# Two gated cross-attention layers followed by a routed top-two expert layer

A Trainium2 kernel in Tile, and a series of changes to it. Each change is traced through the code, then its result is given.

The kernel keeps the activations of four batches in `x` and runs two cross-attention layers, each with a gated addition back into `x`, and then a routed expert phase. `Steps` holds a list of functions per step; `st.run()` issues them in step order, and some of these functions call `st.spread` to place further functions on later steps. In the first layer `max0` finds row maxima of the scores with TensorE and VectorE, `exp0` runs ten steps behind it with ScalarE, and `av0` runs one step behind `exp0` and accumulates into the PSUM tile `av`. Scores and helper results pass through the PSUM pools `p_s`, `p_st` and `p_mm`, whose slots are reused once a tile's readers are done. The framework derives the semaphores from the reads and writes of each tile, and `route` finally writes a batch to `out` and sends its rows to `xs_d`.

## The inputs

The reference program's inputs, by name, type and shape:

~~~text
x: float32 [4, 512, 256]
ctx_2048: float32 [4, 512, 512]
g_xattn: float32 [2]
g_ffn: float32 [2]
L0_xattn_w_qkv: float32 [768, 256]
L0_xattn_w_proj: float32 [256, 256]
L0_xattn_b_proj: float32 [256]
L0_ffn_Win: float32 [256, 64]
L0_ffn_bin_: float32 [64]
L0_ffn_W1: float32 [64, 16]
L0_ffn_b1: float32 [64, 16]
L0_ffn_W2: float32 [64, 16]
L0_ffn_b2: float32 [64]
L0_ffn_Wout: float32 [64, 256]
L0_ffn_bout: float32 [256]
L1_xattn_Wq: float32 [256, 1024]
L1_xattn_Wkv: float32 [512, 2048]
L1_xattn_null_kv: float32 [2, 64]
L1_xattn_Wout: float32 [1024, 256]
L1_xattn_ln_scale: float32 [256]
L1_xattn_ln_bias: float32 [256]
L1_ffn_Wg: float32 [256, 8]
L1_ffn_bg: float32 [8]
L1_ffn_W1: float32 [8, 256, 1024]
L1_ffn_W2: float32 [8, 1024, 256]
L1_ffn_W3: float32 [8, 256, 1024]
~~~

## The kernel

This version passes the check below. Parts that the changes do not touch are left out, as marked.

~~~python
from contextlib import ExitStack
import concourse.bass as bass
import concourse.tile as tile
from concourse import mybir
from concourse.masks import make_identity
from concourse._compat import with_exitstack
FP = mybir.dt.float32
FR = mybir.dt.float32r
BF = mybir.dt.bfloat16
I32 = mybir.dt.int32
AF = mybir.ActivationFunctionType
ALU = mybir.AluOpType
AX = mybir.AxisListType
PSUM = bass.MemoryType.PSUM
DRAM = bass.MemoryType.DRAM
NOSYNC = mybir.DependencyInfo(mybir.DependencyClass.NoSync, mybir.DependencyReason.DATA)
B, N, D, C = 4, 512, 256, 512
NT = B * N
NTILE = NT // 128
QT = N // 128
H = 16
E = 8
XW = 257
NSLOT = (2 * NT - E) // 128 + E
SKEW = 2
STOP = "x4"
class Steps:
    def __init__(self):
        self.at = {}
    def add(self, step, fn):
        self.at.setdefault(step, []).append(fn)
    def spread(self, first, end, fns):
        for i, fn in enumerate(fns):
            self.add(first + i * (end - first) // len(fns), fn)
    def run(self):
        s = min(self.at)
        while s <= max(self.at):
            for fn in self.at.get(s, []):
                fn()
            s += 1
@with_exitstack
def tile_flamingo(ctx: ExitStack, tc: tile.TileContext, a: dict, out: bass.AP):
    nc = tc.nc
    def split(hi, lo, src, eng=None):
        (eng or nc.scalar.copy)(hi, src)
        nc.vector.tensor_tensor(lo, src, hi.bitcast(FP), ALU.subtract)
    def mm3(o, lh, ll, rh, rl, first=True, last=True):
        nc.tensor.matmul(o, lh, rh, start=first, stop=False)
        nc.tensor.matmul(o, lh, rl, start=False, stop=False)
        nc.tensor.matmul(o, ll, rh, start=False, stop=last)
    const = ctx.enter_context(tc.tile_pool(name="const", bufs=1))
    ident = const.tile([128, 128], FP, name="ident")
    make_identity(nc, ident)
    x = const.tile([128, NTILE, D], FP, name="x")
    for b in range(B):
        nc.sync.dma_start(
            x[:, b * QT : (b + 1) * QT, :],
            a["x"][b * N : (b + 1) * N, :].rearrange("(n p) d -> p n d", p=128),
        )
    gates = const.tile([128, 4], FP, name="gates")
    nc.scalar.dma_start(gates[:, 0:2], a["g_xattn"].partition_broadcast(128))
    nc.scalar.dma_start(gates[:, 2:4], a["g_ffn"].partition_broadcast(128))
    gt = const.tile([128, 4], FP, name="gt")
    nc.scalar.activation(gt, gates, AF.Tanh)
    stat = ctx.enter_context(tc.tile_pool(name="stat", bufs=4))
    def layernorm(dsts, srcs, eps):
        n = len(srcs)
        st = stat.tile([128, n, 6], FP, name="bnst")
        mv = stat.tile([128, n, 2], FP, name="bnmv")
        for i, src in enumerate(srcs):
            nc.vector.bn_stats(st[:, i], src)
            nc.vector.bn_aggr(mv[:, i], st[:, i])
        v = stat.tile([128, n], FP, name="bnv")
        y = stat.tile([128, n], FP, name="bny")
        t = stat.tile([128, n], FP, name="bnt")
        nc.vector.tensor_scalar(v, mv[:, :, 1], eps, None, ALU.add)
        rsqrt(y, v, t)
        for i, (dst, src) in enumerate(zip(dsts, srcs)):
            nc.vector.tensor_scalar(dst, src, mv[:, i, 0:1], y[:, i : i + 1], ALU.subtract, ALU.mult)
    def rsqrt(y, v, t):
        nc.vector.tensor_scalar(t.bitcast(I32), v.bitcast(I32), 1, None, ALU.logical_shift_right)
        nc.vector.tensor_scalar(y.bitcast(I32), t.bitcast(I32), -1.0, float(0x5F3759DF), ALU.mult, ALU.add)
        for _ in range(3):
            nc.vector.tensor_tensor(t, y, y, ALU.mult)
            nc.vector.tensor_tensor(t, t, v, ALU.mult)
            nc.vector.tensor_scalar(t, t, -0.5, 1.5, ALU.mult, ALU.add)
            nc.vector.tensor_tensor(y, y, t, ALU.mult)
    iota8 = const.tile([128, 8], FP, name="iota8")
    nc.gpsimd.iota(iota8, [[1, 8]], base=-8, channel_multiplier=0, allow_small_or_imprecise_dtypes=True)
    row8 = const.tile([128, 8], FP, name="row8")
    nc.gpsimd.iota(row8, [[NT, 8]], base=0, channel_multiplier=0, allow_small_or_imprecise_dtypes=True)
    tokid = const.tile([128, NTILE], I32, name="tokid")
    nc.gpsimd.iota(tokid, [[128, NTILE]], base=0, channel_multiplier=1)
    tri = const.tile([128, 128], BF, name="tri")
    nc.gpsimd.memset(tri, 1.0)
    nc.gpsimd.affine_select(tri, tri, [[1, 128]], ALU.is_gt, 0.0, base=0, channel_multiplier=-1)
    onesb = const.tile([128, 128], BF, name="onesb")
    nc.gpsimd.memset(onesb, 1.0)
    count = const.tile([128, 8], FP, name="count")
    nc.gpsimd.memset(count, 0.0)
    psum = ctx.enter_context(ExitStack())
    p_mm = psum.enter_context(tc.tile_pool(name="p_mm", bufs=2, space=PSUM))
    p_s = psum.enter_context(tc.tile_pool(name="p_s", bufs=3, space=PSUM))
    p_st = psum.enter_context(tc.tile_pool(name="p_st", bufs=2, space=PSUM))
    p_av = psum.enter_context(tc.tile_pool(name="p_av", bufs=1, space=PSUM))
    dram = ctx.enter_context(tc.tile_pool(name="dram", bufs=1, space=DRAM))
    pools = ctx.enter_context(ExitStack())
    nvb = const.tile([12, 128], BF, name="nvb")
    ndb = const.tile([12, 128], BF, name="ndb")
    with tc.tile_pool(name="nullp", bufs=1) as npool:
        nvf = npool.tile([12, 128], FP, name="nvf")
        nc.scalar.dma_start(nvf[:, 0:64], a["null_kv"][1].partition_broadcast(12))
        nc.scalar.dma_start(nvf[:, 64:128], a["null_kv"][1].partition_broadcast(12))
        nmask = npool.tile([12, 4, 128], FP, name="nmask")
        nc.scalar.dma_start(nmask, a["nmask"])
        nv3 = npool.tile([12, 3, 128], BF, name="nv3")
        nvr = npool.tile([12, 128], FP, name="nvr")
        nc.vector.tensor_copy(nv3[:, 0], nvf)
        nc.vector.tensor_tensor(nvr, nvf, nv3[:, 0], ALU.subtract)
        nc.vector.tensor_copy(nv3[:, 1], nvr)
        nc.vector.tensor_tensor(nv3[:, 2], nvr, nv3[:, 1], ALU.subtract)
        nvs = npool.tile([12, 3, 128], FP, name="nvs")
        nc.vector.tensor_tensor(nvs, nv3, nmask[:, 0:3], ALU.mult)
        nc.vector.tensor_tensor(nvr, nvs[:, 0], nvs[:, 1], ALU.add)
        nc.vector.tensor_tensor(nvb, nvr, nvs[:, 2], ALU.add)
        nc.vector.tensor_copy(ndb, nmask[:, 3])
    wbig = pools.enter_context(tc.tile_pool(name="wbig", bufs=1))
    work = pools.enter_context(tc.tile_pool(name="work", bufs=2))
    vpool = pools.enter_context(tc.tile_pool(name="vpool", bufs=2))
    av = p_av.tile([128, N], FP, name="av")
    nc.vector.memset(av, 0.0)
    scr = {}
    for b in range(B):
        scr["k0", b] = dram.tile([3, D, 2 * N], BF, name=f"k0_{b}")
        scr["q0", b] = dram.tile([3, D, N], BF, name=f"q0_{b}")
        scr["k1", b] = dram.tile([2, 1024, N], FP, name=f"k1_{b}")
        scr["q1", b] = dram.tile([2, 1024, N], FP, name=f"q1_{b}")
        scr["v1", b] = dram.tile([N, 1024], FP, name=f"v1_{b}")
    xs_d = dram.tile([8 * NT + 128, XW], FP, name="xs_d")
    def load_split(pool, src, k, n, tag):
        w = pool.tile([128, 2, k, n], FR, name=tag)
        for kk in range(k):
            for n0 in range(0, n, N):
                n1 = min(n, n0 + N)
                r = work.tile([128, N], FP, name="raw")
                nc.scalar.dma_start(r[:, : n1 - n0], src[kk * 128 : (kk + 1) * 128, n0:n1])
                split(w[:, 0, kk, n0:n1], w[:, 1, kk, n0:n1], r[:, : n1 - n0], nc.vector.tensor_copy)
        return w[:, 0], w[:, 1]
    def split3(dst, src, scale):
        n = src.shape[-1]
        r1 = work.tile([128, n], FP, name="r1")
        nc.scalar.activation(dst[:, 0, :], src, AF.Copy, scale=scale)
        nc.vector.scalar_tensor_tensor(r1, src, scale, dst[:, 0, :], ALU.mult, ALU.subtract)
        nc.vector.tensor_copy(dst[:, 1, :], r1)
        nc.vector.tensor_tensor(dst[:, 2, :], r1, dst[:, 1, :], ALU.subtract)
    QPART = [0, 0, 1, 1, 0, 2]
    KPART = [0, 1, 0, 1, 2, 0]
    box = {}
    def normT(b):
        def norm():
            xn = box["xn", b] = work.tile([128, QT, D], FP, name="xn", bufs=1)
            layernorm([xn[:, t] for t in range(QT)], [x[:, b * QT + t, :] for t in range(QT)], 1e-5)
        def tr(k):
            if k == 0:
                box["xnT", b] = work.tile([128, 2, 2, N], FR, name="xnT")
            xnT, xn = box["xnT", b], box["xn", b]
            pt = p_mm.tile([128, N], FP, name="mm")
            for t in range(QT):
                nc.tensor.transpose(pt[:, t * 128 : (t + 1) * 128], xn[:, t, k * 128 : (k + 1) * 128], ident)
            split(xnT[:, 0, k, :], xnT[:, 1, k, :], pt)
        return [norm, lambda: tr(0), lambda: tr(1)]
    wq0 = load_split(wbig, a["w_qkvT"], 2, 3 * D, "wA")
    def prep0(b):
        kscr, qscr = scr["k0", b], scr["q0", b]
        def loads():
            v0 = box["v0", b] = vpool.tile([128, 8, H, 17], FP, name="v")
            nc.gpsimd.memset(v0[:, :, :, 16:17], 1.0)
            for c in range(QT):
                nc.sync.dma_start(
                    v0[:, c, :, 0:16],
                    a["ctx"][b, c * 128 : (c + 1) * 128, D : 2 * D].rearrange("p (h d) -> p h d", h=H),
                )
        def ek(k):
            ekt = work.tile([128, N], FP, name="raw")
            nc.sync.dma_start(ekt, a["ctxT"][b, k * 128 : (k + 1) * 128, :])
            parts = work.tile([128, 3, N], BF, name="st2")
            split3(parts, ekt, 1.0)
            nc.gpsimd.dma_start(kscr[:, k * 128 : (k + 1) * 128, 0:N].rearrange("s p n -> p s n"), parts)
        def qk(w, m):
            xnT = box["xnT", b]
            ps = p_mm.tile([128, N], FP, name="mm")
            cols = slice(w * D + m * 128, w * D + (m + 1) * 128)
            for k in range(2):
                mm3(ps, wq0[0][:, k, cols], wq0[1][:, k, cols], xnT[:, 0, k, :], xnT[:, 1, k, :], k == 0, k == 1)
            parts = work.tile([128, 3, N], BF, name="st2")
            split3(parts, ps, 0.25 if w == 0 else 1.0)
            dst = (qscr if w == 0 else kscr)[:, m * 128 : (m + 1) * 128, (0 if w == 0 else N) :]
            nc.gpsimd.dma_start(dst.rearrange("s p n -> p s n"), parts)
        def vv(t):
            xnT = box["xnT", b]
            ps = p_mm.tile([128, D], FP, name="mm")
            tok = slice(t * 128, (t + 1) * 128)
            for k in range(2):
                mm3(ps, xnT[:, 0, k, tok], xnT[:, 1, k, tok], wq0[0][:, k, 2 * D :], wq0[1][:, k, 2 * D :], k == 0, k == 1)
            nc.scalar.copy(box["v0", b][:, QT + t, :, 0:16], ps.rearrange("p (h d) -> p h d", h=H))
# ... lines 206 to 213 left out
    with ExitStack() as kv:
        kvw = kv.enter_context(tc.tile_pool(name="kvw", bufs=1))
        kvx = kv.enter_context(tc.tile_pool(name="kvx", bufs=5))
        kvs = kv.enter_context(tc.tile_pool(name="kvs", bufs=2))
        wkv = kvw.tile([128, 2, 4, 2048], FR, name="wkv")
        cts = {}
        def ctx_part(b, k):
            r = kvs.tile([128, N], FP, name="ctr")
            nc.sync.dma_start(r, a["ctxT"][b, k * 128 : (k + 1) * 128, :])
            t = kvx.tile([128, 2, N], FR, name="ct")
            split(t[:, 0], t[:, 1], r)
            cts[b, k] = t
        z = kvs.tile([128, XW], FP, name="z", bufs=1)
        nc.gpsimd.memset(z, 0.0)
        nc.gpsimd.iota(z[:, D : D + 1].bitcast(I32), [[0, 1]], base=NT, channel_multiplier=1)
        def fill(i0, i1):
            nc.gpsimd.dma_start(
                xs_d[i0 * 128 : i1 * 128, :].rearrange("(n p) d -> p n d", p=128),
                z[:, None, :].to_broadcast([128, i1 - i0, XW]),
            )
        for k in range(4):
            ctx_part(0, k)
            for half in range(4):
                cols = slice(half * N, half * N + N)
                r = work.tile([128, N], FP, name="raw")
                nc.scalar.dma_start(r, a["Wkv"][k * 128 : (k + 1) * 128, cols])
                split(wkv[:, 0, k, cols], wkv[:, 1, k, cols], r, nc.vector.tensor_copy)
        for b in range(B):
            for m in range(8):
                ps = p_st.tile([128, N], FP, name="st")
# ... lines 244 to 247 left out
                st = kvs.tile([128, 2, N], FR, name="kst")
                split(st[:, 0], st[:, 1], ps)
                nc.sync.dma_start(scr["k1", b][:, cols, :].rearrange("s p n -> p s n"), st.bitcast(FP))
                at = (b * 8 + m) * 4
                fill(at, at + (4 if at < 8 * NT // 128 - 4 else 5))
            for t in range(QT):
                tok = slice(t * 128, (t + 1) * 128)
                for half in range(2):
                    ps = p_st.tile([128, N], FP, name="st")
# ... lines 257 to 260 left out
                    st = kvs.tile([128, N], FP, name="vst")
# ... lines 262 to 266 left out
    wp = pools.enter_context(tc.tile_pool(name="wsmall", bufs=1))
    opool = pools.enter_context(tc.tile_pool(name="ops", bufs=3))
    pp = pools.enter_context(tc.tile_pool(name="pp", bufs=12))
    otp = pools.enter_context(tc.tile_pool(name="ot", bufs=9))
    tmp = pools.enter_context(tc.tile_pool(name="tmp", bufs=2))
    def load(name, src, shape):
        t = wp.tile(shape, FP, name=name)
        nc.scalar.dma_start(t, src)
        return t
    wpr = load("wpr", a["w_projT"].rearrange("(k p) n -> p k n", p=128), [128, 2, D])
    winh, winl = load_split(wp, a["Win"], 2, 64, "win")
    rep = wp.tile([128, 8, 128], FR, name="rep")
    for k in range(2):
        r_ = work.tile([128, N], FP, name="raw")
        nc.scalar.dma_start(r_, a["rep"][:, k * N : (k + 1) * N])
        nc.vector.tensor_copy(rep[:, 4 * k : 4 * k + 4], r_.rearrange("p (i f) -> p i f", f=128))
    w2m = load("w2m", a["w2mask"], [128, 2, 32])
    w2c = load("w2c", a["W2c"], [128, 8])
    w2b = wp.tile([128, 8, 32], FP, name="w2b")
    for i in range(8):
        nc.vector.tensor_scalar(w2b[:, i], w2m[:, i // 4], w2c[:, i : i + 1], None, ALU.mult)
    def gated(name, src, gate):
        t = load(name, src.partition_broadcast(128), [128, D])
        nc.vector.tensor_scalar(t, t, gate, None, ALU.mult)
        return t
    bpr = gated("bpr", a["b_proj"], gt[:, 0:1])
    bou = gated("bou", a["bout"], gt[:, 2:3])
    gsc = gated("gsc", a["ln_scale"], gt[:, 1:2])
    gbi = gated("gbi", a["ln_bias"], gt[:, 1:2])
    bin_ = load("bin", a["bin_"], [64, 1])
    w1c = load("w1c", a["W1c"], [128, 8])
    b1c = load("b1c", a["b1c"], [128, 8])
    b2p = load("b2p", a["b2p"], [128, 1])
    wop = load("wop", a["Woutp"], [128, D])
    wo1 = load("wo1", a["Wout1"].rearrange("(k p) n -> p k n", p=128), [128, 8, D])
    wg = load("wg", a["Wg"].rearrange("(k p) n -> p k n", p=128), [128, 2, 8])
    bg = load("bg", a["bg"].partition_broadcast(128), [128, 8])
    ones64 = wp.tile([128, 64], FP, name="ones64")
    nc.gpsimd.memset(ones64, 1.0)
    nkb = wp.tile([128, 64], FP, name="nkb")
    nc.scalar.dma_start(nkb, a["null_kv"][0].partition_broadcast(128))
    def load_ops0(g):
        b, gg = divmod(g, 4)
        ops = box["ops", g] = opool.tile([98, 12 * N], BF, name="ops")
        qo = box["qo", g] = ops[:, 0 : 4 * N].rearrange("p (h n) -> p h n", h=4)
        ko = box["ko", g] = ops[:, 4 * N :].rearrange("p (h n) -> p h n", h=4)
        nc.gpsimd.memset(ko[96:98], 1.0)
        rows = slice(gg * 64, gg * 64 + 64)
        for i in range(6):
            nc.sync.dma_start(
                qo[i * 16 : i * 16 + 16], scr["q0", b][QPART[i], rows, :].rearrange("(h d) n -> d h n", d=16)
            )
            nc.sync.dma_start(
                ko[i * 16 : i * 16 + 16], scr["k0", b][KPART[i], rows, :].rearrange("(h d) n -> d h n", d=16)
            )
    def max0(g, c):
        qo, ko = box["qo", g], box["ko", g]
        if c == 0:
            box["m2", g] = tmp.tile([128, 4, QT, 2], FP, name="m2")
        m2 = box["m2", g]
        for i in range(4 * c, 4 * c + 4):
            h, t, j = i // 8, i // 2 % 4, i % 2
            ps = p_s.tile([128, N], FP, name="s")
            nc.tensor.matmul(
                ps, qo[0:96, h, t * 128 : (t + 1) * 128], ko[0:96, h, j * N : (j + 1) * N], start=True, stop=True
            )
            nc.vector.tensor_reduce(m2[:, h, t, j : j + 1], ps, AX.X, ALU.max)
        if c == 7:
            mx = tmp.tile([128, 16], FP, name="mx")
            nc.vector.tensor_reduce(mx, m2.rearrange("p h t j -> p (h t) j"), AX.X, ALU.max)
            mb = tmp.tile([128, 16], BF, name="mb")
            nc.vector.tensor_scalar(mb, mx, -1.0, None, ALU.mult)
            mn = tmp.tile([128, 32], FP, name="mn")
            nc.vector.tensor_copy(mn[:, 0:16], mb)
            nc.vector.scalar_tensor_tensor(mn[:, 16:32], mx, -1.0, mb, ALU.mult, ALU.subtract)
            mt = p_mm.tile([32, 128], FP, name="mm")
            nc.tensor.transpose(mt, mn, ident)
            mr = tmp.tile([32, 128], BF, name="mr")
            nc.scalar.copy(mr, mt)
            nc.scalar.dma_start(qo[96:98], mr)
    def exp_into(ps):
        pt = pp.tile([128, N], FP, name="pt")
        nc.scalar.activation(pt, ps, AF.Exp)
        return pt
    def exp0(g, c):
        qo, ko = box["qo", g], box["ko", g]
        pts = []
        for h in range(4):
            ps = p_st.tile([128, N], FP, name="st")
            nc.tensor.matmul(ps, ko[:, h, c * 128 : (c + 1) * 128], qo[:, h, :], start=True, stop=True)
            pts.append(exp_into(ps))
        box["p", g, c] = pts
    def side_by_side(mms):
        first = mms[-1]()
        for mm in mms[:-1]:
            tc.add_manual_dep(mm().ins, first.ins.name, NOSYNC, reason="column tiles side by side")
    def av0(g, c):
        b, gg = divmod(g, 4)
        pts, v0 = box.pop(("p", g, c)), box["v0", b]
        side_by_side([
            lambda h=h: nc.tensor.matmul(
                av[h * 32 : h * 32 + 17, :], v0[:, c, gg * 4 + h, :], pts[h], start=c == 0, stop=c == 7
            )
            for h in range(4)
        ])
        if c < 7:
            return
        if gg % 2 == 0:
            box["o", b, gg // 2] = otp.tile([128, QT, 128], FP, name="ot")
        o = box["o", b, gg // 2]
        sb = pp.tile([128, N], FP, name="pt")
        nc.scalar.copy(sb, av)
        ot = p_mm.tile([128, QT, 4, 32], FP, name="mm")
        for t in range(QT):
            nc.tensor.transpose(ot[:, t].rearrange("p h d -> p (h d)"), sb[:, t * 128 : (t + 1) * 128], ident)
        rd = tmp.tile([128, QT, 4], FP, name="rd")
        nc.vector.reciprocal(rd, ot[:, :, :, 16])
        at = gg % 2 * 64
        nc.vector.tensor_tensor(
            o[:, :, at : at + 64].rearrange("p t (h d) -> p t h d", h=4),
            ot[:, :, :, 0:16],
            rd[:, :, :, None].to_broadcast([128, QT, 4, 16]),
            ALU.mult,
        )
    def add_to_x(b, t, ps, gate, bias):
        xt = x[:, b * QT + t, :]
        xb = work.tile([128, D], FP, name="raw")
        nc.gpsimd.tensor_tensor(xb, xt, bias, ALU.add)
        nc.vector.scalar_tensor_tensor(xt, ps, gate, xb, ALU.mult, ALU.add)
    def tail0(b):
        oT = {}
        def tr(k):
            o = box["o", b, k]
            pt = p_mm.tile([128, N], FP, name="mm")
            for t in range(QT):
                nc.tensor.transpose(pt[:, t * 128 : (t + 1) * 128], o[:, t, :], ident)
            oT[k] = otp.tile([128, N], FP, name="ot")
            nc.scalar.copy(oT[k], pt)
        def proj(t):
            ps = p_mm.tile([128, D], FP, name="mm")
            for k in range(2):
                nc.tensor.matmul(ps, oT[k][:, t * 128 : (t + 1) * 128], wpr[:, k, :], start=k == 0, stop=k == 1)
            add_to_x(b, t, ps, gt[:, 0:1], bpr)
        return [lambda: tr(0), lambda: tr(1)] + [(lambda t=t: proj(t)) for t in range(QT)]
    def ffn0(b):
        hid, lb = {}, {}
        def s():
            xnT = box["xnT", b]
            ss = lb["ss"] = pp.tile([128, N], FR, name="pt")
            ps = p_mm.tile([64, N], FP, name="mm")
            for k in range(2):
                mm3(ps, winh[:, k, :], winl[:, k, :], xnT[:, 0, k, :], xnT[:, 1, k, :], k == 0, k == 1)
            nc.scalar.activation(ss[0:64], ps, AF.Identity, bias=bin_)
            nc.vector.scalar_tensor_tensor(ss[64:128], ps, bin_, ss[0:64].bitcast(FP), ALU.add, ALU.subtract)
        def hidden(i):
            ps = p_mm.tile([128, N], FP, name="mm")
            nc.tensor.matmul(ps, rep[:, i, :], lb["ss"], start=True, stop=True)
            hid[i] = pp.tile([128, N], FP, name="pt")
            nc.scalar.activation(hid[i], ps, AF.Relu, bias=b1c[:, i : i + 1], scale=w1c[:, i : i + 1])
        def gg(r):
            if r == 0:
                lb["g"] = p_mm.tile([128, N], FP, name="mm")
            side_by_side([
                lambda j=j, i=r * 4 + j: nc.tensor.matmul(
                    lb["g"][j * 32 : j * 32 + 32, :], w2b[:, i, :], hid[i], start=r == 0, stop=r == 1
                )
                for j in range(4)
            ])
            if r == 1:
                lb["gs"] = pp.tile([128, N], FP, name="pt")
                nc.scalar.activation(lb["gs"], lb["g"], AF.Identity, bias=b2p)
        def o(t):
            ps = p_mm.tile([128, D], FP, name="mm")
            nc.tensor.matmul(ps, lb["gs"][:, t * 128 : (t + 1) * 128], wop, start=True, stop=True)
            add_to_x(b, t, ps, gt[:, 2:3], bou)
# ... lines 442 to 447 left out
    def weights1():
        wq = box["wq1"] = load_split(wbig, a["Wq"], 2, 1024, "wA")
        wn = work.tile([128, 2, H], FP, name="wn", bufs=1)
        for k in range(2):
            for i in range(2):
                pr = work.tile([128, N], FP, name="raw")
# ... lines 454 to 458 left out
        wns = box["wn"] = wp.tile([128, 2, 2, H], FR, name="wns")
        split(wns[:, 0], wns[:, 1], wn, nc.vector.tensor_copy)
    def prep1(b):
        def q(m):
            wq, xnT = box["wq1"], box["xnT", b]
            ps = p_mm.tile([128, N], FP, name="mm")
            cols = slice(m * 128, (m + 1) * 128)
            for k in range(2):
                mm3(ps, wq[0][:, k, cols], wq[1][:, k, cols], xnT[:, 0, k, :], xnT[:, 1, k, :], k == 0, k == 1)
            st = work.tile([128, 2, N], FR, name="st2")
            nc.scalar.activation(st[:, 0], ps, AF.Copy, scale=0.125)
            nc.vector.scalar_tensor_tensor(st[:, 1], ps, 0.125, st[:, 0].bitcast(FP), ALU.mult, ALU.subtract)
            nc.gpsimd.dma_start(scr["q1", b][:, cols, :].rearrange("s p n -> p s n"), st.bitcast(FP))
        def null():
            xnT, wns = box["xnT", b], box["wn"]
            ps = p_mm.tile([128, QT, H], FP, name="mm")
            for t in range(QT):
                tok = slice(t * 128, (t + 1) * 128)
                for k in range(2):
                    mm3(ps[:, t], xnT[:, 0, k, tok], xnT[:, 1, k, tok], wns[:, 0, k], wns[:, 1, k], k == 0, k == 1)
            sn = box["sn", b] = work.tile([128, H, QT], FP, name="sn")
            nc.vector.tensor_copy(sn.rearrange("p h t -> p t h"), ps)
        return normT(b) + [null] + [(lambda m=m: q(m)) for m in range(8)]
    def load_ops1(p):
        b, pr = divmod(p, 8)
        ops = opool.tile([98, 8, N], FR, name="ops")
        aq, bq, ak, bk = (ops[:, 2 * i : 2 * i + 2] for i in range(4))
# ... lines 486 to 495 left out
        if pr % 4 == 0:
            v = box["v1", b, pr // 4] = vpool.tile([128, 4, N], FP, name="v")
# ... lines 498 to 500 left out
    def max1(p, c):
        b, pr = divmod(p, 8)
        aq, bq, ak, bk = box["ops1", p]
        if c == 0:
            box["m1", p] = tmp.tile([128, 2, QT], FP, name="m1")
        m1 = box["m1", p]
        for i in range(2 * c, 2 * c + 2):
            h, t = i // 4, i % 4
            ps = p_s.tile([128, N], FP, name="s")
            nc.tensor.matmul(ps, aq[0:96, h, t * 128 : (t + 1) * 128], ak[0:96, h, :], start=True, stop=True)
            nc.vector.tensor_reduce(m1[:, h, t : t + 1], ps, AX.X, ALU.max)
        if c < 3:
            return
        sn = box["sn", b][:, 2 * pr : 2 * pr + 2, :]
        mx = tmp.tile([128, 2, QT], FP, name="mx1")
        nc.vector.tensor_tensor(mx, m1, sn, ALU.max)
        mh = tmp.tile([128, 2, QT], FR, name="mh1")
        nc.vector.tensor_scalar(mh, mx, -1.0, None, ALU.mult)
        mn = tmp.tile([128, 2, 2, QT], FP, name="mn1")
        nc.vector.tensor_copy(mn[:, 0], mh.bitcast(FP))
        nc.vector.scalar_tensor_tensor(mn[:, 1], mx, -1.0, mh.bitcast(FP), ALU.mult, ALU.subtract)
        mt = p_mm.tile([16, 128], FP, name="mm")
        nc.tensor.transpose(mt, mn.rearrange("p l h t -> p (l h t)"), ident)
        mr = tmp.tile([16, 128], FR, name="mr1")
        nc.scalar.copy(mr, mt)
        nc.scalar.dma_start(bq[96:98].bitcast(FP), mr.bitcast(FP))
        pn = tmp.tile([128, 2, QT], FP, name="pn")
        nc.vector.tensor_tensor(pn, sn, mx, ALU.subtract)
        nc.scalar.activation(pn, pn, AF.Exp)
        pb = tmp.tile([128, 3, 2, QT], BF, name="pb")
        pd = tmp.tile([128, 2, QT], FP, name="pd")
# ... lines 532 to 535 left out
        pr6 = tmp.tile([128, 2, 6, QT], FP, name="pr6")
        for part, (i, n) in enumerate(((0, 3), (3, 2), (5, 1))):
            nc.vector.tensor_copy(pr6[:, :, i : i + n, :], pb[:, part, :, None, :].to_broadcast([128, 2, n, QT]))
        mt = p_mm.tile([48, 128], FP, name="mm")
        nc.tensor.transpose(mt, pr6.rearrange("p h i t -> p (h i t)"), ident)
        nr = tmp.tile([48, 128], BF, name="nr1")
        nc.scalar.copy(nr, mt)
        npb = box["np", p] = tmp.tile([12, N], BF, name="npb")
        nc.scalar.dma_start(npb, nr)
    def exp1(p, c):
        aq, bq, ak, bk = box["ops1", p]
        pts = []
        keys = slice(c * 128, (c + 1) * 128)
        for h in range(2):
            ps = p_st.tile([128, N], FP, name="st")
            nc.tensor.matmul(ps, ak[0:96, h, keys], aq[0:96, h, :], start=True, stop=False)
            nc.tensor.matmul(ps, bk[:, h, keys], bq[:, h, :], start=False, stop=True)
            pts.append(exp_into(ps))
            if c == 0:
                box["acc", p, h] = pts[-1]
            elif c == 1:
                acc = pp.tile([128, N], FP, name="pt")
                nc.gpsimd.tensor_tensor(acc, box["acc", p, h], pts[-1], ALU.add)
                box["acc", p, h] = acc
            else:
                nc.gpsimd.tensor_tensor(acc := box["acc", p, h], acc, pts[-1], ALU.add)
        box["p1", p, c] = pts
    def av1(p, c):
        b, pr = divmod(p, 8)
        if c == 0:
            nc.tensor.matmul(av, nvb, box["np", p], start=True, stop=False)
        pts, v = box.pop(("p1", p, c)), box["v1", b, pr // 4]
        at = pr % 4 * 128
        side_by_side([
            lambda h=h: nc.tensor.matmul(
                av[h * 64 : h * 64 + 64, :], v[:, c, at + h * 64 : at + h * 64 + 64], pts[h], start=False, stop=c == 3
            )
            for h in range(2)
        ])
    def fin1(p):
        den = p_mm.tile([128, N], FP, name="mm")
# ... lines 577 to 583 left out
        rd = pp.tile([128, N], FP, name="pt")
        nc.vector.reciprocal(rd, den)
        o = box["o1", p] = otp.tile([128, N], FP, name="ot")
        nc.vector.tensor_tensor(o, av, rd, ALU.mult)
    def tail1(b):
        def proj(t):
            if t == 0:
                box["y"] = work.tile([128, QT, D], FP, name="xn", bufs=1)
            ps = p_mm.tile([128, D], FP, name="mm")
            for k in range(8):
                nc.tensor.matmul(
                    ps, box["o1", b * 8 + k][:, t * 128 : (t + 1) * 128], wo1[:, k, :], start=k == 0, stop=k == 7
                )
            nc.scalar.copy(box["y"][:, t, :], ps)
        def norm():
            y = box["y"]
            layernorm([y[:, t] for t in range(QT)], [y[:, t] for t in range(QT)], 1e-6)
            for t in range(QT):
                nc.gpsimd.tensor_tensor(y[:, t], y[:, t], gsc, ALU.mult)
                xt = x[:, b * QT + t, :]
                nc.gpsimd.tensor_tensor(xt, xt, gbi, ALU.add)
                nc.vector.tensor_tensor(xt, xt, y[:, t], ALU.add)
        return [(lambda t=t: proj(t)) for t in range(QT)] + [norm]
    def route(b):
        lb = {}
        q4 = [128, QT, E]
        def norm():
            X = lb["X"] = work.tile([128, QT, D], FP, name="xn", bufs=1)
            layernorm([X[:, t] for t in range(QT)], [x[:, b * QT + t, :] for t in range(QT)], 1e-5)
        def tr(k):
            pt = p_mm.tile([128, N], FP, name="mm")
            for t in range(QT):
                nc.tensor.transpose(pt[:, t * 128 : (t + 1) * 128], lb["X"][:, t, k * 128 : (k + 1) * 128], ident)
            lb["XT", k] = pp.tile([128, N], FP, name="pt")
            nc.scalar.copy(lb["XT", k], pt)
        def logits():
            ps = p_mm.tile(q4, FP, name="mm")
            for t in range(QT):
                for k in range(2):
                    nc.tensor.matmul(
                        ps[:, t], lb["XT", k][:, t * 128 : (t + 1) * 128], wg[:, k], start=k == 0, stop=k == 1
                    )
            L = lb["L"] = tmp.tile(q4, FP, name="L", bufs=1)
            nc.vector.tensor_tensor(L, ps, bg[:, None, :].to_broadcast(q4), ALU.add)
        def wide(v):
            return v[:, :, None].to_broadcast(q4)
        def top(i):
            L = lb["L"]
            m = lb["m", i] = tmp.tile([128, QT], FP, name=f"m_{i}", bufs=1)
            nc.vector.tensor_reduce(m, L, AX.X, ALU.max)
            o = lb["o", i] = tmp.tile(q4, FP, name=f"o_{i}", bufs=1)
            r = tmp.tile([128, QT], FP, name="r_", bufs=1)
            nc.vector.tensor_tensor(o, L, wide(m), ALU.is_equal)
            nc.vector.tensor_tensor(o, o, iota8[:, None, :].to_broadcast(q4), ALU.mult)
            nc.vector.tensor_reduce(r, o, AX.X, ALU.min)
            nc.vector.tensor_tensor(o, iota8[:, None, :].to_broadcast(q4), wide(r), ALU.is_equal)
            if i == 0:
                nc.vector.scalar_tensor_tensor(L, o, -3.0e38, L, ALU.mult, ALU.add)
        def weights():
            w0 = lb["w", 0] = tmp.tile([128, QT], FP, name="w_0", bufs=1)
            w1 = lb["w", 1] = tmp.tile([128, QT], FP, name="w_1", bufs=1)
            nc.vector.tensor_tensor(w1, lb["m", 1], lb["m", 0], ALU.subtract)
            nc.scalar.activation(w1, w1, AF.Exp)
            nc.vector.tensor_scalar(w0, w1, 1.0, None, ALU.add)
            nc.vector.reciprocal(w0, w0)
            nc.vector.tensor_tensor(w1, w1, w0, ALU.mult)
        def rank():
            m = tmp.tile(q4, BF, name="msk", bufs=1)
            nc.vector.tensor_tensor(m, lb["o", 0], lb["o", 1], ALU.add)
            ps = p_mm.tile([128, 2, QT, E], FP, name="mm")
            m2 = m.rearrange("p t e -> p (t e)")
            nc.tensor.matmul(ps[:, 0].rearrange("p t e -> p (t e)"), tri, m2, start=True, stop=True)
            nc.tensor.matmul(ps[:, 1].rearrange("p t e -> p (t e)"), onesb, m2, start=True, stop=True)
            pos = lb["pos"] = tmp.tile(q4, FP, name="pos", bufs=1)
            for t in range(QT):
                nc.vector.tensor_tensor(pos[:, t], ps[:, 0, t], count, ALU.add)
                nc.vector.tensor_tensor(count, ps[:, 1, t], count, ALU.add)
            nc.vector.tensor_tensor(pos, pos, row8[:, None, :].to_broadcast(q4), ALU.add)
        def place(i):
            o = lb["o", i]
            pf = tmp.tile([128, QT], FP, name="pf", bufs=1)
            nc.vector.tensor_tensor(o, o, lb["pos"], ALU.mult)
            nc.vector.tensor_reduce(pf, o, AX.X, ALU.add)
            pi = lb["pi", i] = tmp.tile([128, QT], I32, name=f"pi_{i}", bufs=1)
            nc.vector.tensor_copy(pi, pf)
        def send(t, i):
            xr = pp.tile([128, N], FP, name="pt")
            nc.vector.tensor_scalar(xr[:, 0:D], lb["X"][:, t], lb["w", i][:, t : t + 1], None, ALU.mult)
            nc.vector.tensor_copy(xr[:, D : D + 1].bitcast(I32), tokid[:, b * QT + t : b * QT + t + 1])
            nc.gpsimd.indirect_dma_start(
                out=xs_d[:, :], out_offset=bass.IndirectOffsetOnAxis(ap=lb["pi", i][:, t : t + 1], axis=0),
                in_=xr[:, 0:XW], in_offset=None,
            )
        def begin():
            xb = x[:, b * QT : (b + 1) * QT, :]
            nc.vector.scalar_tensor_tensor(xb, lb["X"], gt[:, 3:4], xb, ALU.mult, ALU.add)
            nc.sync.dma_start(out[b * N : (b + 1) * N, :].rearrange("(n p) d -> p n d", p=128), xb)
        return (
            [norm, lambda: tr(0), lambda: tr(1), logits, lambda: top(0), lambda: top(1), rank, weights,
             lambda: place(0), lambda: place(1)]
            + [(lambda t=t, i=i: send(t, i)) for t in range(QT) for i in range(2)]
            + [begin]
        )
    st = Steps()
    G, P = 4 * B, 8 * B
    T1 = 8 * G
    load_ops0(0)
    for b in range(B):
        if b:
            st.add(32 * b - 24, lambda b=b: st.spread(32 * b - 23, 32 * b - 9, prep0(b)))
        e = 32 * b + 40 + SKEW
        st.add(e, lambda b=b, e=e: st.spread(e + 1, e + 6, tail0(b)))
        st.add(e + 6, lambda b=b, e=e: st.spread(e + 7, e + 17, ffn0(b)))
    for g in range(1, G):
        st.add(8 * g - 6, lambda g=g: load_ops0(g))
    for s in range(T1 + 8 + SKEW + 1):
        g, c = divmod(s - 8 - SKEW - 1, 8)
        if 0 <= g < G:
            st.add(s, lambda g=g, c=c: av0(g, c))
        g, c = divmod(s - 8 - SKEW, 8)
        if 0 <= g < G:
            st.add(s, lambda g=g, c=c: exp0(g, c))
        g, c = divmod(s, 8)
        if 0 <= g < G:
            st.add(s, lambda g=g, c=c: max0(g, c))
    st.add(32 * (B - 1) - 8, weights1)
    D1 = 6
    for b in range(B):
        at = T1 + 32 * b - 26
        if b == B - 1:
            at = max(at, 32 * b + 40 + SKEW + 18)
        st.add(at, lambda b=b, at=at: st.spread(at + 1, at + 18, prep1(b)))
    for p in range(P):
        st.add(T1 + D1 + 4 * p - 3, lambda p=p: load_ops1(p))
    for s in range(4 * P + 16):
        t = T1 + D1 + s
        p, c = divmod(s - 4 - SKEW - 1, 4)
        if 0 <= p < P:
            st.add(t, lambda p=p, c=c: av1(p, c))
            if c == 3:
                st.add(t, lambda p=p: fin1(p))
                if p % 8 == 7:
                    st.add(t, lambda b=p // 8, t=t: st.spread(t + 1, t + 6, tail1(b)))
                    st.add(t + 6, lambda b=p // 8, t=t: st.spread(t + 7, t + 15, route(b)))
        p, c = divmod(s - 4 - SKEW, 4)
        if 0 <= p < P:
            st.add(t, lambda p=p, c=c: exp1(p, c))
        p, c = divmod(s, 4)
        if 0 <= p < P:
            st.add(t, lambda p=p, c=c: max1(p, c))
    st.run()
    pools.close()
    psum.close()
    slot = ctx.enter_context(tc.tile_pool(name="slot", bufs=1))
    wraw = ctx.enter_context(tc.tile_pool(name="wraw", bufs=6))
    wsp = ctx.enter_context(tc.tile_pool(name="wsp", bufs=5))
    hp = ctx.enter_context(tc.tile_pool(name="hp", bufs=2))
    p_h = ctx.enter_context(tc.tile_pool(name="p_h", bufs=4, space=PSUM))
    p_t = ctx.enter_context(tc.tile_pool(name="p_t", bufs=2, space=PSUM))
    p_y = ctx.enter_context(tc.tile_pool(name="p_y", bufs=2, space=PSUM))
    s8 = [1, NSLOT, E]
    tl = slot.tile([1, E], FP, name="tl")
    ti = slot.tile([1, E], I32, name="ti")
    end = slot.tile([1, E], FP, name="end")
    beg = slot.tile([1, E], FP, name="beg")
    nc.vector.tensor_scalar(tl, count[0:1], 127.0, None, ALU.add)
    nc.vector.tensor_copy(ti, tl)
    nc.vector.tensor_scalar(ti, ti, 7, None, ALU.arith_shift_right)
# ... lines 752 to 756 left out
    si = slot.tile(s8, FP, name="si")
    nc.gpsimd.iota(si, [[1, NSLOT], [0, E]], base=0, channel_multiplier=0, allow_small_or_imprecise_dtypes=True)
    after = slot.tile(s8, FP, name="after")
    inn = slot.tile(s8, FP, name="inn")
# ... lines 761 to 767 left out
    sf = slot.tile([1, 2, NSLOT], FP, name="sf")
    nc.vector.tensor_reduce(sf[:, 0], after, AX.X, ALU.add)
    nc.vector.tensor_scalar(sf[:, 0], sf[:, 0], float(E - 1), None, ALU.min)
    nc.vector.tensor_reduce(sf[:, 1], si, AX.X, ALU.add)
    nc.vector.scalar_tensor_tensor(
        sf[:, 1], after[:, :, E - 1], float(E * NT), sf[:, 1], ALU.mult, ALU.add
    )
    sidx = slot.tile([1, 2, NSLOT], I32, name="sidx")
    nc.vector.tensor_copy(sidx, sf)
    def weights(s):
        e = nc.sync.value_load(sidx[0:1, 0, s : s + 1], min_val=0, max_val=E - 1)
        ws = []
        for i, (name, n) in enumerate((("W1", 1024), ("W3", 1024), ("W2", D))):
            r = wraw.tile([128, 2048], FP, name="wr")
# ... lines 782 to 785 left out
            w = wsp.tile([128, 2, 2048], FR, name="w")
# ... lines 787 to 790 left out
    def rows(s):
        r0 = nc.sync.value_load(sidx[0:1, 1, s : s + 1], min_val=0, max_val=E * NT)
        xt = hp.tile([128, XW], FP, name="xt", bufs=3)
        nc.sync.dma_start(xt, xs_d[bass.ds(r0, 128), :])
        pt = p_t.tile([128, 2, 128], FP, name="t")
        for k in range(2):
            nc.tensor.transpose(pt[:, k], xt[:, k * 128 : (k + 1) * 128], ident)
        xT = hp.tile([128, 2, 2, 128], FR, name="xT")
        split(xT[:, 0], xT[:, 1], pt)
        return xt, xT
    def halves(xT, ws):
        hs = []
        for j in range(2):
            cols = slice(j * N, j * N + N)
            ps = []
            for w in ws[:2]:
                p = p_h.tile([128, N], FP, name="h")
# ... lines 808 to 810 left out
            g = hp.tile([128, N], FP, name="g")
            nc.scalar.activation(g, ps[0], AF.Silu)
            h = hp.tile([128, N], FP, name="hh")
# ... lines 814 to 816 left out
    def outs(xt, hs, w2):
        y = p_y.tile([128, D], FP, name="y")
        for j in range(2):
            pt = p_t.tile([128, 4, 128], FP, name="t")
            for i in range(4):
                nc.tensor.transpose(pt[:, i], hs[j][:, i * 128 : (i + 1) * 128], ident)
            hT = hp.tile([128, 2, 4, 128], FR, name="hT")
# ... lines 824 to 827 left out
        ys = hp.tile([128, D], FP, name="ys")
# ... lines 829 to 895 left out
def kernel(**inputs):
# ... lines 897 to 901 left out
    for name, v in layout(inputs).items():
        v = np.ascontiguousarray(v)
        arrays[f"in_{name}_dram"] = v
        aps[name] = nc.dram_tensor(
            f"in_{name}_dram", v.shape, mybir.dt.from_np(v.dtype), kind="ExternalInput"
        ).ap()
    o = nc.dram_tensor("out_0_dram", (NT + 128, D), FP, kind="ExternalOutput").ap()
# ... lines 909 to 913 left out
~~~

## The check

Each version is built for the chip and then run in the instruction-level simulator with its race detector on. The run must end, and the outputs must be finite and agree with the reference within bounds. A version can fail by a data race (a PSUM bank conflict among them), a semaphore race, a deadlock, NaN or inf, wrong values, a read of memory that it has not written, or a refusal by the build. The simulator fills memory that was never written with NaN and refuses most reads of bytes that still belong to an earlier tile. Tile gives a tile its slot at its first write; tiles of one tag take their slots in the order in which the code first writes them, while other ready work may be reordered; a deadlock over slots is found when the kernel is built.

## Change 1, to the kernel above

~~~diff
--- before.py
+++ after.py
@@ -100,8 +100,8 @@
     nc.gpsimd.memset(count, 0.0)
     psum = ctx.enter_context(ExitStack())
     p_mm = psum.enter_context(tc.tile_pool(name="p_mm", bufs=2, space=PSUM))
-    p_s = psum.enter_context(tc.tile_pool(name="p_s", bufs=3, space=PSUM))
-    p_st = psum.enter_context(tc.tile_pool(name="p_st", bufs=2, space=PSUM))
+    p_s = psum.enter_context(tc.tile_pool(name="p_s", bufs=2, space=PSUM))
+    p_st = psum.enter_context(tc.tile_pool(name="p_st", bufs=3, space=PSUM))
     p_av = psum.enter_context(tc.tile_pool(name="p_av", bufs=1, space=PSUM))
     dram = ctx.enter_context(tc.tile_pool(name="dram", bufs=1, space=DRAM))
     pools = ctx.enter_context(ExitStack())
@@ -319,12 +319,12 @@
             nc.sync.dma_start(
                 ko[i * 16 : i * 16 + 16], scr["k0", b][KPART[i], rows, :].rearrange("(h d) n -> d h n", d=16)
             )
-    def max0(g, c):
+    def max0(g, c, part):
         qo, ko = box["qo", g], box["ko", g]
-        if c == 0:
+        if c == 0 and part == 0:
             box["m2", g] = tmp.tile([128, 4, QT, 2], FP, name="m2")
         m2 = box["m2", g]
-        for i in range(4 * c, 4 * c + 4):
+        for i in (4 * c + part,):
             h, t, j = i // 8, i // 2 % 4, i % 2
             ps = p_s.tile([128, N], FP, name="s")
             nc.tensor.matmul(
@@ -348,14 +348,13 @@
         pt = pp.tile([128, N], FP, name="pt")
         nc.scalar.activation(pt, ps, AF.Exp)
         return pt
-    def exp0(g, c):
+    def exp0(g, c, part):
         qo, ko = box["qo", g], box["ko", g]
-        pts = []
-        for h in range(4):
+        pts = box.setdefault(("p", g, c), [])
+        for h in (part,):
             ps = p_st.tile([128, N], FP, name="st")
             nc.tensor.matmul(ps, ko[:, h, c * 128 : (c + 1) * 128], qo[:, h, :], start=True, stop=True)
             pts.append(exp_into(ps))
-        box["p", g, c] = pts
     def side_by_side(mms):
         first = mms[-1]()
         for mm in mms[:-1]:
@@ -700,12 +699,13 @@
         g, c = divmod(s - 8 - SKEW - 1, 8)
         if 0 <= g < G:
             st.add(s, lambda g=g, c=c: av0(g, c))
-        g, c = divmod(s - 8 - SKEW, 8)
-        if 0 <= g < G:
-            st.add(s, lambda g=g, c=c: exp0(g, c))
-        g, c = divmod(s, 8)
-        if 0 <= g < G:
-            st.add(s, lambda g=g, c=c: max0(g, c))
+        for part in range(4):
+            g, c = divmod(s, 8)
+            if 0 <= g < G:
+                st.add(s, lambda g=g, c=c, part=part: max0(g, c, part))
+            g, c = divmod(s - 8 - SKEW, 8)
+            if 0 <= g < G:
+                st.add(s, lambda g=g, c=c, part=part: exp0(g, c, part))
     st.add(32 * (B - 1) - 8, weights1)
     D1 = 6
     for b in range(B):
~~~

The change splits `max0` and `exp0` into four parts issued alternately within a step, and moves one PSUM buffer from `p_s` to `p_st`. Two things are to be checked: whether `av0` pops a `pts` list holding all four heads in order, and whether the `c == 7` block of `max0` reads `m2` only after every column of it has been written.

At step `s` the list holds `av0` for index `s - 11`, and after it, for each `part` from 0 to 3, `max0` for index `s` and `exp0` for index `s - 10`. `exp0(g, c, part)` appends head `part` to the list under `("p", g, c)`, so the four parts of one key run in one step and append heads 0, 1, 2, 3. `av0` pops that key one step later. The list is complete and in head order.

`m2` has 4 × 4 × 2 = 32 columns, and each call writes only column `i = 4 * c + part`. The block below the loop is guarded by `if c == 7:` alone, so it runs in all four parts. At `part` 0 the column is 28, which is `m2[:, 3, 2, 0]`; columns 29, 30 and 31 belong to parts that are issued later. The first `tensor_reduce` into `mx` reads all 32, so in group 0 it reads three unwritten columns, and the simulator refuses that. A chip would not be harmed, since the pass at `part` 3 rewrites `qo[96:98]` from a full `m2` before any `exp0` of the group.

Verdict: it reads memory that it has not written, or goes out of bounds.

Result: the version read memory that it had not written, or went out of bounds.

~~~text
RuntimeError: Attempt to read data for sbuf tensor m2_1674 (id: 189) accessed memory that's partially uninitialized
~~~

## Change 2, to the kernel above

~~~diff
--- before.py
+++ after.py
@@ -319,19 +319,19 @@
             nc.sync.dma_start(
                 ko[i * 16 : i * 16 + 16], scr["k0", b][KPART[i], rows, :].rearrange("(h d) n -> d h n", d=16)
             )
-    def max0(g, c):
+    def max0(g, c, part):
         qo, ko = box["qo", g], box["ko", g]
-        if c == 0:
+        if c == 0 and part == 0:
             box["m2", g] = tmp.tile([128, 4, QT, 2], FP, name="m2")
         m2 = box["m2", g]
-        for i in range(4 * c, 4 * c + 4):
+        for i in (4 * c + part,):
             h, t, j = i // 8, i // 2 % 4, i % 2
             ps = p_s.tile([128, N], FP, name="s")
             nc.tensor.matmul(
                 ps, qo[0:96, h, t * 128 : (t + 1) * 128], ko[0:96, h, j * N : (j + 1) * N], start=True, stop=True
             )
             nc.vector.tensor_reduce(m2[:, h, t, j : j + 1], ps, AX.X, ALU.max)
-        if c == 7:
+        if c == 7 and part == 3:
             mx = tmp.tile([128, 16], FP, name="mx")
             nc.vector.tensor_reduce(mx, m2.rearrange("p h t j -> p (h t) j"), AX.X, ALU.max)
             mb = tmp.tile([128, 16], BF, name="mb")
@@ -348,14 +348,13 @@
         pt = pp.tile([128, N], FP, name="pt")
         nc.scalar.activation(pt, ps, AF.Exp)
         return pt
-    def exp0(g, c):
+    def exp0(g, c, part):
         qo, ko = box["qo", g], box["ko", g]
-        pts = []
-        for h in range(4):
+        pts = box.setdefault(("p", g, c), [])
+        for h in (part,):
             ps = p_st.tile([128, N], FP, name="st")
             nc.tensor.matmul(ps, ko[:, h, c * 128 : (c + 1) * 128], qo[:, h, :], start=True, stop=True)
             pts.append(exp_into(ps))
-        box["p", g, c] = pts
     def side_by_side(mms):
         first = mms[-1]()
         for mm in mms[:-1]:
@@ -700,12 +699,13 @@
         g, c = divmod(s - 8 - SKEW - 1, 8)
         if 0 <= g < G:
             st.add(s, lambda g=g, c=c: av0(g, c))
-        g, c = divmod(s - 8 - SKEW, 8)
-        if 0 <= g < G:
-            st.add(s, lambda g=g, c=c: exp0(g, c))
-        g, c = divmod(s, 8)
-        if 0 <= g < G:
-            st.add(s, lambda g=g, c=c: max0(g, c))
+        for part in range(4):
+            g, c = divmod(s, 8)
+            if 0 <= g < G:
+                st.add(s, lambda g=g, c=c, part=part: max0(g, c, part))
+            g, c = divmod(s - 8 - SKEW, 8)
+            if 0 <= g < G:
+                st.add(s, lambda g=g, c=c, part=part: exp0(g, c, part))
     st.add(32 * (B - 1) - 8, weights1)
     D1 = 6
     for b in range(B):
~~~

The change splits `max0` and `exp0` into four parts each and issues them alternately within a step. Two things are to be checked: whether the block under `c == 7 and part == 3` runs once per group with all of `m2` written, and whether the list that `exp0` builds through `box.setdefault` holds four tiles in head order when `av0` pops it.

`max0(g, c, part)` writes the one column `i = 4 * c + part`. With `c` from 0 to 7 and `part` from 0 to 3, `i` takes each value from 0 to 31 once, and `h, t, j = i // 8, i // 2 % 4, i % 2` maps these onto the 4 × 4 × 2 columns of `m2`. The tile is created only at `c == 0 and part == 0`. The guarded block is entered once per group, after its own call has written column 31, so its reduce reads 32 written columns. Its DMA into `qo[96:98]` is issued in step 8g + 7, and the first `exp0` of group g in step 8g + 10.

All four parts of `exp0` for one `(g, c)` run in one step, in the order 0 to 3, and `box.setdefault` returns the same list each time. Each part appends one tile, so `pts[h]` is head `h`. `av0` stands one step later and pops four entries. Each `s` tile is still read only by its own reduce and each `st` tile of `exp0` only by its own `Exp`, so neither tag's slots wait on a later part.

Verdict: it passes the check.

Result: the version passed the check.

## Change 3, on top of change 2

~~~diff
--- before.py
+++ after.py
@@ -100,8 +100,8 @@
     nc.gpsimd.memset(count, 0.0)
     psum = ctx.enter_context(ExitStack())
     p_mm = psum.enter_context(tc.tile_pool(name="p_mm", bufs=2, space=PSUM))
-    p_s = psum.enter_context(tc.tile_pool(name="p_s", bufs=3, space=PSUM))
-    p_st = psum.enter_context(tc.tile_pool(name="p_st", bufs=2, space=PSUM))
+    p_s = psum.enter_context(tc.tile_pool(name="p_s", bufs=2, space=PSUM))
+    p_st = psum.enter_context(tc.tile_pool(name="p_st", bufs=3, space=PSUM))
     p_av = psum.enter_context(tc.tile_pool(name="p_av", bufs=1, space=PSUM))
     dram = ctx.enter_context(tc.tile_pool(name="dram", bufs=1, space=DRAM))
     pools = ctx.enter_context(ExitStack())
~~~

The change moves one PSUM buffer from `p_s` to `p_st`, leaving two and three. Two things are to be checked: whether the four PSUM pools open together still fit eight banks, and whether each `s` tile in `max0` and `max1` can be released by its own `tensor_reduce` without waiting on a later `s` tile.

While `psum` is open the pools ask for 2 slots in `p_mm`, 2 in `p_s`, 3 in `p_st` and 1 in `p_av`, and each uses a single tag. The printed tiles there are at most [128, 512] in fp32, which is 2 KiB per partition and one bank. The Trainium skill's page "PSUM — Partial Sum Buffer" gives eight such banks, and 2 + 2 + 3 + 1 = 8. `psum.close()` stands before `p_h`, `p_t` and `p_y` are opened, so these do not add to the sum.

In `max0` and `max1` each `s` tile has one writer, a matmul with `start=True, stop=True`, and one reader, the `tensor_reduce` on the next line. The matmul reads only operand tiles and the reduce writes only one column of `m2` or `m1`. Neither takes another `s` tile, so the third tile's slot needs nothing but the first one's reduce, and two slots keep turning over. `m2` itself is finished by the block at `c == 7 and part == 3`, which takes an `mm` tile and no `s` tile. An `st` tile in `exp0` or `exp1` ends at its `Exp`, and a third slot adds no wait.

Verdict: it passes the check.

Result: the version passed the check.

## Change 4, on top of change 3

~~~diff
--- before.py
+++ after.py
@@ -33,11 +33,9 @@
         for i, fn in enumerate(fns):
             self.add(first + i * (end - first) // len(fns), fn)
     def run(self):
-        s = min(self.at)
-        while s <= max(self.at):
-            for fn in self.at.get(s, []):
+        for s in sorted(self.at):
+            for fn in self.at[s]:
                 fn()
-            s += 1
 @with_exitstack
 def tile_flamingo(ctx: ExitStack, tc: tile.TileContext, a: dict, out: bass.AP):
     nc = tc.nc
~~~

The change makes `Steps.run` iterate over `sorted(self.at)` instead of counting up to a re-evaluated `max(self.at)`. Two things are to be checked: whether functions that `st.spread` appends to an already listed step are there before `run` reaches it, and whether every step first created during the run, including those for the last batch's `tail1` and `route`, is still visited.

`add` uses `setdefault(step, [])` and appends to the list stored there, and the loop `for fn in self.at[s]` reads that list only when step `s` is reached. The calls of `st.spread` name a first step at least one past the step that issues them. For example, step 8 spreads `prep0(1)` over steps from 9 on, which already exist. Functions appended to a listed step are therefore there in time.

`sorted(self.at)` builds its list of keys once, before any function has run. The first layer fills steps 0 to 138, and the second fills 134 to 268. For `p` = 31 the last `av1` falls on s = 134, so t = 128 + 6 + 134 = 268, and `st.add(t + 6, ...)` adds step 274. Step 268 spreads `tail1(3)` over 269 to 273, and step 274 spreads `route(3)` over 275 to 282. Step 274 was added before the run and is in the fixed list, but none of 269 to 273 and 275 to 282 is, so none of the functions of `tail1(3)` and `route(3)` runs. `begin()` for batch 3 never writes `out[1536:2048]`, and `send` puts none of its token ids into `xs_d`. Those 512 × 256 outputs keep the NaN of unwritten memory.

Verdict: it produces NaN or inf.

Result: the version produced NaN or inf.

~~~text
output 0 (4, 512, 256): relative error nan (under 2e-2 is asked for); farthest at (3, 0, 0): nan for 1.4243663549423218; 131072 of 524288 elements are not finite
~~~
